# A change to a kernel

A Trainium2 kernel in raw Bass. Each change is traced through the code before it is run; then its result is given, and at the end why.

## The inputs

The reference program's inputs, by name, type and shape:

~~~text
L0_attn_x: float32 [8, 512, 128]
L0_attn_W_DKV: float32 [128, 32]
L0_attn_W_UK: float32 [32, 128]
L0_attn_W_UV: float32 [32, 128]
L0_attn_W_UQ: float32 [128, 128]
L0_attn_W_O: float32 [128, 128]
L0_ffn_w_gate: float32 [352, 128]
L0_ffn_w_up: float32 [352, 128]
L0_ffn_w_down: float32 [128, 352]
L1_attn_qkv_w: float32 [384, 128]
L1_attn_qkv_b: float32 [384]
L1_attn_out_w: float32 [128, 128]
L1_attn_out_b: float32 [128]
L1_attn_decay_alpha: float32 [16]
L1_ffn_Wg: float32 [128, 32]
L1_ffn_W1: float32 [32, 128, 128]
L1_ffn_b1: float32 [32, 128]
L1_ffn_W2: float32 [32, 128, 128]
L1_ffn_b2: float32 [32, 128]
~~~

## The kernel

This version passes the check below. Parts that the changes do not touch are left out, as marked.

~~~python
from contextlib import ExitStack
import numpy as np
import concourse.bass as bass
from concourse import mybir
F32 = mybir.dt.float32
BF16 = mybir.dt.bfloat16
I32 = mybir.dt.int32
ALU = mybir.AluOpType
ACT = mybir.ActivationFunctionType
AX = mybir.AxisListType.X
P = 128
D = 128
SEQS = 8
T = 512
NT = T // P
TILES = SEQS * NT
HEADS = 16
# ... lines 18 to 22 left out
EXPERTS = 32
SLOT_TILES = 96
HALF = HEADS // 2
GROUP = 4
STEP_GROUPS = 3
# ... lines 28 to 37 stand in the diff
K_PARTS = (0, 1, 2, 0, 1, 0)
PRODUCT_ROWS = len(Q_PARTS) * HD
# ... lines 40 to 60 left out
def value_groups(layer):
    units = score_units(layer)[1]
# ... lines 63 to 78 left out
def script(k):
# ... lines 80 to 84 left out
    side = []
# ... lines 86 to 100 left out
    if routed_sequence(k) is not None:
        side += [("R", 0), ("R", 1), ("R", 2), ("R", 3), ("RN", 0), ("R", 4)]
        if routed_sequence(k) == SEQS - 1:
# ... lines 104 to 111 stand in the diff
    n_slots = max(len(units_a), 1)
    next_a = 0
# ... lines 114 to 139 left out
class Counts:
# ... lines 141 to 144 left out
    def at(self, k):
        return self.c[k]
MISC = ("PJ", "PN", "V", "MT", "OT", "ONT", "WO", "EX", "EH", "EY", "XT", "LG", "RN", "TE", "CT", "CB")
class Net:
    def __init__(self, nc, ins, out):
        self.nc, self.ins, self.out = nc, ins, out
        self.ctx = ExitStack()
    def sb(self, name, shape, dt=F32, ctx=None):
        return (ctx or self.ctx).enter_context(self.nc.sbuf_tensor(name, shape, dt))
    def pb(self, name, shape, dt=F32, ctx=None):
        return (ctx or self.ctx).enter_context(self.nc.psum_tensor(name, shape, dt))
    def sem(self, name, ctx=None):
        return (ctx or self.ctx).enter_context(self.nc.semaphore(name))
    def dram(self, name, shape, dt=F32):
        return self.nc.dram_tensor(name, shape, dt, kind="Internal").ap()
def load_constants(n, f):
    nc, I = n.nc, n.ins
    n.x = n.sb("x", [P, TILES, D])
    n.ident = n.sb("ident", [P, P])
# ... lines 164 to 168 left out
    n.zeros = n.sb("zeros", [P, T])
    n.ones_b = n.sb("ones_b", [P, P], BF16)
    n.upper = n.sb("upper", [P, P], BF16)
    n.xnT_dram = n.dram("xnT_dram", (SEQS, D, T))
# ... lines 173 to 181 stand in the diff
    n.memset_sem = n.sem("ones_set")
    n.Q = n.sb("Q", [ROWS, 4, HALF, T], BF16)
# ... lines 184 to 188 left out
    A = HEADS + 1
# ... lines 190 to 195 left out
    w_zeroed, w_loaded = n.sem("w_zeroed", f), n.sem("w_loaded", f)
    with ExitStack() as k, nc.Block() as block:
# ... lines 198 to 213 left out
        def _(sp):
            sp.dma_start(raw[:, 0:1], I["alpha_rows"]).then_inc(loaded, 16)
            sp.dma_start(raw[:, 1:A], I["alpha_all"]).then_inc(loaded, 16)
            sp.dma_start(pat[:], I["c_qpat"]).then_inc(loaded, 16)
            sp.dma_start(n.ident[:], I["c_ident"]).then_inc(n.x_sem, 16)
            for s in range(4):
                sp.dma_start(n.x[:, 8 * s:8 * s + 8, :], x_v[:, 8 * s:8 * s + 8, :]).then_inc(n.x_sem, 16)
# ... lines 221 to 225 left out
            for s, name in enumerate(("L0_ffn_w_gate", "L0_ffn_w_up")):
                for q in range(FFC):
                    m = P if q < 2 else rem
# ... lines 229 to 238 stand in the diff
                             (n.dist, "c_dist"), (n.upper, "c_upper")):
                pool.dma_start(dst[:], I[src]).then_inc(n.const_sem, 16)
        @block.vector
        def _(dve):
# ... lines 243 to 250 left out
            def then(ins):
                nonlocal step
                ins.then_inc(v, 1)
                step += 1
                dve.wait_ge(v, step)
# ... lines 256 to 277 left out
def quant_scales(dve, v, am, sc, rs, sem, base):
    dve.tensor_reduce(am, v, AX, ALU.max, apply_absolute_value=True).then_inc(sem, 1)
    dve.wait_ge(sem, base + 1)
    dve.tensor_scalar(sc, am, 1.0 / 6.0, 1e-12, ALU.mult, ALU.max).then_inc(sem, 1)
    dve.wait_ge(sem, base + 2)
    dve.reciprocal(rs, sc).then_inc(sem, 1)
def quant_grid(dve, v, rs, x, unit, sem, base):
    dve.wait_ge(sem, base + 3)
    dve.tensor_tensor(blocks(x), blocks(v), bc(rs, BLK), ALU.mult).then_inc(sem, 1)
    dve.wait_ge(sem, base + 4)
    dve.tensor_scalar(unit.bitcast(I32), x.bitcast(I32), EXPONENT, None, ALU.bitwise_and).then_inc(sem, 1)
    dve.wait_ge(sem, base + 5)
    dve.tensor_scalar(unit, unit, 1.0, ROUND_HALVES, ALU.max, ALU.mult).then_inc(sem, 1)
    dve.wait_ge(sem, base + 6)
    dve.tensor_tensor(x, x, unit, ALU.add).then_inc(sem, 1)
# ... lines 293 to 334 left out
    nc, I = n.nc, n.ins
# ... lines 336 to 384 left out
    for it in (-2, -1, 0, 1):
        iteration(it, 0)
    with engine.Fori(0, 2) as g:
        for it in (2, 3):
            iteration(it, g)
    for it in range(6, SEQS + 1):
        iteration(it, 0)
def ffn(n):
    nc = n.nc
    HW = NT * FF
    with ExitStack() as c:
# ... lines 396 to 414 left out
        S = {x: n.sem("ffn_" + x, c) for x in (
            "normed", "xn_turned", "xn_kept", "x_grid", "x_q", "xq_turned", "xq_kept", "gate_up", "silu",
            "h_ready", "h_grid", "h_q", "hq_turned", "hq_kept", "down", "added")}
        stored = [n.sem(f"ffn_xnT_stored{p}", c) for p in range(2)]
        slots_zeroed = n.sem("slots_zeroed", c)
        rem = FF - 2 * P
        with nc.Block() as block:
# ... lines 422 to 430 stand in the diff
                        sp.wait_ge(S["xn_kept"], b + 1)
                        sp.dma_start(n.xnT_dram[bass.ds(b, 1)].rearrange("o d t -> d (o t)"),
                                     xnT[:, p, :]).then_inc(stored[p], 16)
# ... lines 434 to 440 stand in the diff
                    base = QUANT_STEPS * b
# ... lines 442 to 445 left out
                def scale(w, b, p, turned):
# ... lines 447 to 449 left out
                    dve.tensor_tensor(blocks(buf[w + "t"][:, p]), blocks(buf[w + "n"][:]),
                                      bc(buf[w + "sc"][:], BLK), ALU.mult).then_inc(S[w + "_q"], 1)
                def sx(b, p):
                    if not (isinstance(b, int) and b < 2):
                        dve.wait_ge(S["xn_turned"], b - 1)
                    for i in range(NT):
                        tile = b * NT + i
                        dve.tensor_scalar(buf["xv"][:, p, i * D:(i + 1) * D],
                                          n.x[:, bass.ds(tile, 1), :].rearrange("p o k -> p (o k)"),
                                          n.mean[:, bass.ds(tile, 1)], n.rstd[:, bass.ds(tile, 1)],
                                          ALU.subtract, ALU.mult).then_inc(S["normed"], 1)
# ... lines 461 to 468 left out
                def multiply(b, p, tiles):
                    for i in tiles:
                        dve.wait_ge(S["silu"], NT * b + i + 1)
                        dve.tensor_tensor(buf["hv"][:, p, i * FF:(i + 1) * FF], ps_u[:, i % 2, 0:FF],
                                          silu[:, i % 2, :], ALU.mult).then_inc(S["h_ready"], 1)
# ... lines 474 to 477 left out
                def s10(b, p):
                    dve.wait_ge(S["down"], b + 1)
                    xv = n.x[:, bass.ds(b * NT, NT), :]
                    dve.tensor_tensor(xv, ps_d[:], xv, ALU.add).then_inc(S["added"], 1)
                run_ffn_steps(dve, [(0, sh), (1, sm), (0, sh_rest), (1, sm_rest), (2, sx), (-1, s10)])
                dve.wait_ge(S["added"], SEQS)
# ... lines 484 to 565 left out
def load_attention_weights(n, sp, layer):
    I, a = n.ins, n.aw[layer]
# ... lines 568 to 581 left out
    for dst, src in loads:
        sp.dma_start(dst, src).then_inc(n.aw_loaded[layer], 16)
# ... lines 584 to 597 left out
def attention(n):
    nc, I = n.nc, n.ins
    with ExitStack() as c:
        L = "a_"
# ... lines 602 to 618 left out
        psM = n.pb(L + "psM", [P, T], ctx=c)
        scr = n.dram(L + "stack", (2, 2, HEADS, PRODUCT_ROWS, T), BF16)
        a_ready = n.sem(L + "scores_for_max_ready", c)
        a_free = n.sem(L + "maxima_taken", c)
# ... lines 623 to 626 left out
        misc_free = n.sem(L + "misc_read", c)
# ... lines 628 to 636 left out
        xn1 = n.sb("xn1", [P, NT, D], ctx=c)
        xnT1 = n.sb("xnT1", [P, T], ctx=c)
        stats = n.sb("ln_stats", [P, NT, 6], ctx=c)
# ... lines 640 to 646 stand in the diff
            return Counts([sum(x[0] in kinds for x in scripts[k]) for k in range(STEPS)])
        nA, nB, nM, nO = counts("A"), counts("B"), counts(*MISC), counts("OC")
# ... lines 649 to 654 left out
        def misc_index(k, pos):
            return nM.at(k) + sum(x[0] in MISC for x in scripts[k][:pos])
        def find_misc(k, what):
            return misc_index(k, scripts[k].index(what))
# ... lines 659 to 661 left out
            return 32 * loads(half) + (16 if layer_of(half) == 1 else 0)
# ... lines 663 to 689 stand in the diff
                                         "slots_ready", "tile_experts_ready"))
# ... lines 691 to 704 stand in the diff
                def load_xnT(b):
                    src = n.xnT_dram if b < SEQS else n.xnT1_dram
                    sp.dma_start(xnT[:, b % 2, :], src[b % SEQS:b % SEQS + 1].rearrange("o d t -> d (o t)")
# ... lines 708 to 732 left out
                def load_weights(e, first_tile):
                    for t in range(GROUP):
                        x = sp.value_load(n.tile_expert[0:1, first_tile + t:first_tile + t + 1], min_val=0, max_val=EXPERTS - 1)
                        sp.dma_start(ew[:, e, t, :], I["expert_w"][bass.ds(x, 1)].rearrange("o d h -> d (o h)")
# ... lines 737 to 742 stand in the diff
                    if k == 0:
                        load_xnT(1)
                    for pos, (what, arg) in enumerate(scripts[k]):
# ... lines 746 to 754 left out
                        elif what == "MT":
                            sp.wait_ge(misc_free, misc_index(k, pos) + 1)
# ... lines 757 to 760 left out
                            if k % 2 == 0 and k // 2 + 1 < 2 * SEQS:
                                if k // 2 + 1 >= SEQS:
                                    sp.wait_ge(xnT1_stored, 16 * (k // 2 + 2 - SEQS))
# ... lines 764 to 774 stand in the diff
                            sp.dma_start(n.xnT1_dram[b:b + 1].rearrange("o d t -> d (o t)"), xnT1[:]).then_inc(xnT1_stored, 16)
                    if k + 2 < HALVES:
                        if k >= 2:
                            sp.wait_ge(b_ready, nB.at(k + 1))
# ... lines 779 to 781 left out
                        if LAYER_HALVES <= k + 2 < LAYER_HALVES + 4:
                            load_bias_rows(k + 2)
# ... lines 784 to 797 stand in the diff
                    step(k)
                sp.wait_ge(misc_free, nM.at(STEPS))
                store_x(SEQS - 1, SEQS)
                sp.wait_ge(out_stored, 16 * SEQS)
            @block.tensor
            def _(pe):
# ... lines 804 to 809 left out
                def step(k):
                    t = k % 2
                    for pos, (what, arg) in enumerate(scripts[k]):
                        if what in MISC:
                            idx = misc_index(k, pos)
                            if idx:
                                pe.wait_ge(misc_free, idx)
# ... lines 817 to 843 left out
                        elif what == "MT":
                            pe.wait_ge(max_split, 4 * nMT.at(k) + 4)
# ... lines 846 to 859 left out
                        elif what == "RN":
# ... lines 861 to 866 left out
                            for i in range(NT):
                                m = pe.matmul(psM[:, NT * E:(NT + 1) * E], n.ones_b[:], flat[:, i * E:(i + 1) * E],
                                              start=(i == 0), stop=(i == NT - 1))
# ... lines 870 to 876 stand in the diff
                                pe.wait_ge(combined, SEQS)
                            for i in range(NT):
                                m = pe.transpose(psM[0:E, i * P:(i + 1) * P], combine[:, arg * NT + i, :], n.ident[:])
                            m.then_inc(misc_ready, 1)
                        elif what == "CB":
                            for i in range(NT):
                                m = pe.matmul(psM[:, i * D:(i + 1) * D], ct[:, i * P:(i + 1) * P], n.b2[:], start=True, stop=True)
                            m.then_inc(misc_ready, 1)
# ... lines 885 to 891 stand in the diff
                            for i in range(GROUP):
                                m = pe.matmul(psM[:, i * P:(i + 1) * P], ew[:, arg, i, 0:D], xT[:, arg, i * P:(i + 1) * P],
# ... lines 894 to 900 left out
                        elif what == "A":
# ... lines 902 to 908 left out
                            if u >= 2:
                                pe.wait_ge(a_free, u - 1)
# ... lines 911 to 935 left out
                        elif what == "PV":
                            layer = layer_of(k - 2)
                            members = value_groups(layer)[arg]
                            if arg == 0 and nO.at(k):
                                pe.wait_ge(o_copied, nO.at(k))
                            pe.wait_ge(p_ready, nB.at(k) + members[-1] + 1)
# ... lines 942 to 972 left out
            def _(act):
                def project(k, pos, b, arg):
                    layer = b // SEQS
                    act.wait_ge(misc_ready, misc_index(k, pos) + 1)
                    if arg == "C":
                        act.activation(ckv[:, b % 2, :], psM[0:LATENT, :], ACT.Copy).then_inc(misc_free, 1)
# ... lines 979 to 989 left out
                    act.activation(parts[:, s, 0, :], psM[:], f, bias=bias, scale=scale).then_inc(misc_free, 1)
                def step(k):
# ... lines 992 to 995 left out
                    for pos, (what, arg) in enumerate(scripts[k]):
                        if what in ("PJ", "PN"):
                            project(k, pos, 0 if what == "PJ" else k // 2 + 1, arg)
                        elif what == "MT":
                            act.wait_ge(misc_ready, misc_index(k, pos) + 1)
                            if k > 2:
                                act.wait_ge(max_loaded[(k - 3) % 4], 48 * loads(k - 3))
                            act.activation(mparts[:, (k - 1) % 2, :], psM[0:3 * HALF, :], ACT.Copy).then_inc(misc_free, 1)
# ... lines 1004 to 1012 left out
                        elif what == "OC":
                            act.wait_ge(pv_done, nPV.at(k + 1))
# ... lines 1015 to 1018 left out
                        elif what == "XT":
                            act.wait_ge(misc_ready, misc_index(k, pos) + 1)
                            if finished(k):
                                act.wait_ge(xnT1_stored, 16 * finished(k))
                            act.activation(xnT1[:], psM[:], ACT.Copy).then_inc(misc_free, 1)
# ... lines 1024 to 1026 left out
                        elif what == "R" and arg == 3:
                            act.wait_ge(gap_ready, routed_sequence(k) + 1)
# ... lines 1029 to 1036 stand in the diff
                            act.wait_ge(misc_ready, misc_index(k, pos) + 1)
                            for i in range(GROUP):
                                m = act.activation(hT[:, arg, i * P:(i + 1) * P], psM[:, i * P:(i + 1) * P], ACT.Gelu,
                                                   bias=ew[:, arg, i, 2 * D:2 * D + 1])
                            m.then_inc(misc_free, 1)
                        elif what == "ONT":
                            act.wait_ge(misc_ready, misc_index(k, pos) + 1)
                            act.activation(ONT[:], psM[:], ACT.Copy).then_inc(misc_free, 1)
# ... lines 1045 to 1047 left out
            def _(dve):
                chained = 0
                def then(ins):
                    nonlocal chained
                    ins.then_inc(chain, 1)
                    chained += 1
                    dve.wait_ge(chain, chained)
# ... lines 1055 to 1061 left out
                def route(b, stage):
# ... lines 1063 to 1066 left out
                    if stage == 0:
                        then(dve.tensor_reduce(mx, logits[:], AX, ALU.max))
                        dve.tensor_tensor(pr[:], logits[:], bc(mx, E), ALU.subtract).then_inc(shifted, 1)
# ... lines 1070 to 1077 left out
                    elif stage == 3:
                        find_top(top2, id2, hot_b[1])
                        dve.tensor_tensor(count[:], hot_b[0], hot_b[1], ALU.add).then_inc(count_ready, 1)
                        dve.tensor_tensor(dif, top2, top1, ALU.subtract).then_inc(gap_ready, 1)
                    elif stage == 4:
# ... lines 1083 to 1088 left out
                        dve.tensor_tensor(combine[:, tiles, :], eq[:], pr[:], ALU.add).then_inc(combined, 1)
                def place(stage):
                    if stage == 0:
# ... lines 1092 to 1094 left out
                        then(dve.tensor_copy(ends[0][:], nt[:]))
                        for at, d in enumerate((1, 2, 4, 8, 16)):
# ... lines 1097 to 1103 stand in the diff
                        then(dve.tensor_scalar(first[:], first[:], float(P), None, ALU.mult))
                        then(dve.tensor_tensor(before[:], before[:], first[:].unsqueeze(1).broadcast_to([P, TILES, E]), ALU.add))
                    else:
                        j = stage - 1
# ... lines 1108 to 1120 stand in the diff
                    dve.tensor_tensor(f, f, msplit[:, :, 0, :], ALU.subtract).then_inc(max_split, 1)
                    dve.wait_ge(max_split, base + 2)
# ... lines 1123 to 1125 left out
                def step(k):
                    for pos, (what, arg) in enumerate(scripts[k]):
                        if what == "A":
# ... lines 1129 to 1132 left out
                            dve.wait_ge(a_ready, u + 1)
                            src = psA[:, u % 2, :, 0:w] if T // w == 1 else \
# ... lines 1135 to 1144 stand in the diff
                                dve.wait_ge(misc_ready, find_misc(k - 1, ("MT", 0)) + 1)
                            split_max(maxes[:, (k - 1) % 2], 4 * nMT.at(k))
                        elif what == "LS":
                            b = finished(k)
                            base = 12 * b
                            dve.wait_ge(misc_free, find_misc(k, ("WO", 0)) + 1)
# ... lines 1151 to 1153 left out
                            dve.tensor_tensor(mean[:], stats[:, :, 1], stats[:, :, 4], ALU.add).then_inc(ln_step, 1)
                            dve.tensor_tensor(dm[:], stats[:, :, 1], stats[:, :, 4], ALU.subtract).then_inc(ln_step, 1)
                            dve.tensor_tensor(m2[:], stats[:, :, 2], stats[:, :, 5], ALU.add).then_inc(ln_step, 1)
                            dve.wait_ge(ln_step, base + 7)
                            dve.tensor_scalar(mean[:], mean[:], 0.5, None, ALU.mult).then_inc(ln_step, 1)
                            dve.tensor_tensor(dm[:], dm[:], dm[:], ALU.mult).then_inc(ln_step, 1)
                            dve.wait_ge(ln_step, base + 9)
                            dve.scalar_tensor_tensor(m2[:], dm[:], float(P // 4), m2[:], ALU.mult, ALU.add).then_inc(ln_step, 1)
                            dve.wait_ge(ln_step, base + 10)
                            dve.tensor_scalar(m2[:], m2[:], 1.0 / D, EPS, ALU.mult, ALU.add).then_inc(ln_step, 1)
                        elif what == "LN":
# ... lines 1165 to 1168 left out
                            if b:
                                dve.wait_ge(xn_copied, b)
# ... lines 1171 to 1174 left out
                        elif what == "LG":
                            dve.wait_ge(misc_ready, misc_index(k, pos) + 1)
                            dve.tensor_copy(logits[:], psM[:, 0:NT * E].rearrange("p (i e) -> p i e", e=E)).then_inc(misc_free, 1)
                        elif what == "R":
                            if arg == 0:
                                dve.wait_ge(misc_free, find_misc(k - 1, ("LG", 0)) + 1)
                            route(routed_sequence(k), arg)
                        elif what == "RN":
                            b = routed_sequence(k)
                            dve.wait_ge(misc_ready, misc_index(k, pos) + 1)
# ... lines 1185 to 1187 left out
                            dve.tensor_tensor(run[:], psM[:, NT * E:(NT + 1) * E], run[:], ALU.add).then_inc(misc_free, 1)
                            dve.wait_ge(misc_free, misc_index(k, pos) + 1)
                        elif what == "F":
# ... lines 1191 to 1197 stand in the diff
                            dve.tensor_tensor(xv, psM[:].rearrange("p (i d) -> p i d", d=D), xv, ALU.add).then_inc(misc_free, 1)
                        elif what == "EX":
                            dve.wait_ge(misc_ready, misc_index(k, pos) + 1)
# ... lines 1201 to 1207 stand in the diff
                                dve.wait_ge(pv_done, nPV.at(k))
                            src = psM[:].rearrange("p (i r j d) -> p i r j d", i=NT, r=4, j=4)
                            for r in range(4):
                                m = dve.tensor_copy(V[:, (k // 2) % 2, :, r, :, HD * r:HD * (r + 1)], src[:, :, r])
                            m.then_inc(misc_free, 1)
                        elif what == "OT":
                            dve.wait_ge(misc_ready, misc_index(k, pos) + 1)
                            o = psM[:].rearrange("p (m w) -> p m w", w=32)
                            den, val = 16 * (1 - arg), 16 * arg
                            dve.reciprocal(rden[:, arg], o[:, :, den:den + 2]).then_inc(den_ready, 1)
                            dve.wait_ge(den_ready, ot_index(k, pos) + 1)
# ... lines 1219 to 1223 left out
                            ).then_inc(misc_free, 1)
                        elif what == "WO":
                            dve.wait_ge(misc_ready, misc_index(k, pos) + 1)
                            if k == STEPS - 1:
                                dve.wait_ge(added, 2 * TILES)
# ... lines 1229 to 1238 stand in the diff
                for k in range(STEPS):
                    step(k)
# ... lines 1241 to 1261 stand in the diff
                    pool.tensor_tensor(parts3[1], f, n.zeros[0:f.shape[0], :], ALU.add).then_inc(split_step, 1)
                    pool.wait_ge(split_step, base + 2)
                    pool.tensor_tensor(parts3[2], f, parts3[1], ALU.subtract).then_inc(done, 1)
                def step(k):
                    splits = nQK.at(k)
                    for pos, (what, arg) in enumerate(scripts[k]):
                        if what in ("PJ", "PN") and arg != "C":
                            pool.wait_ge(misc_free, misc_index(k, pos) + 1)
                            s = "QK".index(arg)
                            split(qkf[:, s, :], [parts[:, s, x, :] for x in range(3)], 2 * splits, parts_ready)
                            splits += 1
# ... lines 1273 to 1300 stand in the diff
    n = Net(nc, ins, out)
    with n.ctx:
        n.mean = n.sb("mean", [P, TILES])
        n.rstd = n.sb("rstd", [P, TILES])
        with ExitStack() as f:
            load_constants(n, f)
# ... lines 1307 to 1317 stand in the diff
          'L0_ffn_w_gate', 'L0_ffn_w_up', 'L0_ffn_w_down', 'L1_attn_qkv_w', 'L1_attn_qkv_b',
          'L1_attn_out_w', 'L1_attn_out_b', 'L1_attn_decay_alpha', 'L1_ffn_Wg', 'L1_ffn_W1', 'L1_ffn_b1',
          'L1_ffn_W2', 'L1_ffn_b2']
def const_arrays():
# ... lines 1322 to 1331 left out
    for kt in range(NT):
        sign = np.sign(t // P - kt)
# ... lines 1334 to 1339 stand in the diff
        "c_mask_k": np.where(up.T, NEG, 0).astype(np.float32),
        "c_dist": -np.abs(i[:, None] - i[None, :]).astype(np.float32),
        "c_upper": up.astype(np.float32),
# ... lines 1343 to 1349 stand in the diff
    from concourse.bass_utils import run_bass_kernel_spmd
    a = {k: np.ascontiguousarray(inputs[k]) for k in INPUTS}
# ... lines 1352 to 1360 left out
    ins = {k: nc.dram_tensor("in_" + k, v.shape, mybir.dt.from_np(v.dtype), kind="ExternalInput").ap()
# ... lines 1362 to 1366 left out
~~~

## The check

Each version is built for the chip and then run in the instruction-level simulator with its race detector on. The run must end, and the outputs must be finite and agree with the reference within bounds. A version can fail by a data race, a semaphore race, a deadlock, NaN or inf, wrong values, a read of memory that it has not written, or a refusal by the build. The simulator fills memory that was never written with NaN and refuses most reads of bytes that still belong to an earlier tile. The race detector takes semaphore waits and drains, with what follows from them, as order. Queue order serves between TensorE's matmuls and transposes, except in the row-tile case below; on another engine it does not order a compute instruction's write after an earlier compute instruction's read, whatever the distance. It also counts as data races, when nothing orders them, two engines on one PSUM bank and 32-partition quadrant, reads included; two matmuls from different row tiles of one tiling mode into one bank and quadrant; and two Pool instructions in which different Q7 cores both read or both write the same 16 partitions, the cores being counted from each operand's start partition. A wait on an engine's compute instruction covers its earlier compute instructions. Most reads of SBUF or PSUM bytes last written under another tensor's name are refused, padding included.

## Change 1, to the kernel above

~~~diff
--- before.py
+++ after.py
@@ -28,10 +28,11 @@
 LAYER_HALVES = 2 * SEQS
 HALVES = 2 * LAYER_HALVES
 STEPS = HALVES + 2
-EXPERT_STEPS = range(LAYER_HALVES + 6, LAYER_HALVES + 14)
-AFTER = EXPERT_STEPS[-1] + 1
+SCATTER_STEPS = range(LAYER_HALVES + 4, LAYER_HALVES + 8)
+EXPERT_STEPS = range(LAYER_HALVES + 8, LAYER_HALVES + 16)
 assert SLOT_TILES == STEP_GROUPS * GROUP * len(EXPERT_STEPS)
-LOAD_TILES = SLOT_TILES + STEP_GROUPS * GROUP
+ROW = D + 1
+NO_TOKEN = 2 * TILES * P
 EPS = 1e-5
 SCALE = float(1.0 / np.sqrt(np.float32(HD)))
 Q_PARTS = (0, 0, 0, 1, 1, 2)
@@ -104,8 +105,9 @@
             side += [("F", 0), ("TE", 0), ("F", 1), ("F", 2)]
     if k in EXPERT_STEPS:
         side += [(what, e) for what in ("EX", "EH", "EY") for e in range(STEP_GROUPS)]
-    if k in (AFTER, AFTER + 1):
-        side += [(what, b) for b in range(4 * (k - AFTER), 4 * (k - AFTER) + 4) for what in ("CT", "CB")]
+    if k in SCATTER_STEPS[1:3]:
+        first = 4 * (k - SCATTER_STEPS[1])
+        side += [(what, b) for b in range(first, first + 4) for what in ("CT", "CB")]
     done_b = 0
     groups = value_groups(layer_of(k - 2)) if units_b else []
     due = 0
@@ -173,9 +175,10 @@
     n.wg = n.sb("wg", [P, EXPERTS])
     n.b2 = n.sb("b2", [EXPERTS, D])
     n.expert = n.sb("expert", [P, EXPERTS])
-    n.slot_tile = n.sb("slot_tile", [LOAD_TILES, 1])
-    n.xs_dram = n.dram("xs", (LOAD_TILES * P, D))
-    n.ys_dram = n.dram("ys", (SLOT_TILES * P, D))
+    n.slot_tile = n.sb("slot_tile", [SLOT_TILES, 1])
+    n.xs_dram = n.dram("xs", (SLOT_TILES * P, ROW))
+    n.y_dram = n.dram("y", (NO_TOKEN + P, D))
+    n.row_id = n.sb("row_id", [P, 2, TILES], I32)
     n.xnT1_dram = n.dram("xnT1_dram", (SEQS, D, T))
     n.const_sem = n.sem("constants_loaded")
     n.x_sem = n.sem("x_loaded")
@@ -229,10 +232,11 @@
                     sp.dma_start(w[0:m, (s * FFC + q) * D:(s * FFC + q + 1) * D],
                                  I[name][q * P:q * P + m, :]).then_inc(w_loaded, 16)
             sp.dma_start(w[:, 2 * FFC * D:], I["L0_ffn_w_down"]).then_inc(w_loaded, 16)
-            for dst, name in ((n.wg, "L1_ffn_Wg"), (n.b2, "L1_ffn_b2"), (n.expert, "c_expert"), (n.slot_tile, "c_slot_tile")):
+            for dst, name in ((n.wg, "L1_ffn_Wg"), (n.b2, "L1_ffn_b2"), (n.expert, "c_expert"), (n.slot_tile, "c_slot_tile"),
+                              (n.row_id, "c_row_id")):
                 sp.dma_start(dst[:], I[name]).then_inc(n.x_sem, 16)
             sp.wait_ge(w_loaded, 16 * 7)
-            sp.wait_ge(n.x_sem, 16 * 9)
+            sp.wait_ge(n.x_sem, 16 * 10)
         @block.gpsimd
         def _(pool):
             for dst, src in ((n.identb, "c_ident"), (n.mask_q, "c_mask_q"), (n.mask_k, "c_mask_k"),
@@ -422,9 +426,8 @@
             @block.sync
             def _(sp):
                 weights = load_attention_weights(n, sp, 0)
-                for s in range(LOAD_TILES // NT):
-                    sp.dma_start(n.xs_dram[s * NT * P:(s + 1) * NT * P].rearrange("(t p) d -> p t d", p=P),
-                                 n.zeros[:].rearrange("p (t d) -> p t d", d=D)).then_inc(slots_zeroed, 16)
+                for s in range(SLOT_TILES // NT):
+                    sp.dma_start(n.xs_dram[s * NT * P:(s + 1) * NT * P], n.ins["c_no_token"]).then_inc(slots_zeroed, 16)
                 with sp.Fori(0, SEQS // 2) as g:
                     for p in range(2):
                         b = 2 * g + p
@@ -434,7 +437,7 @@
                 for p in range(2):
                     sp.wait_ge(stored[p], 16 * SEQS // 2)
                 sp.wait_ge(n.aw_loaded[0], weights)
-                sp.wait_ge(slots_zeroed, 16 * (LOAD_TILES // NT))
+                sp.wait_ge(slots_zeroed, 16 * (SLOT_TILES // NT))
             @block.vector
             def _(dve):
                 def quantise(w, b, p):
@@ -640,7 +643,8 @@
         mean, dm, m2, sd, rstd = (n.sb("ln_" + x, [P, NT], ctx=c) for x in ("mean", "dm", "m2", "sd", "rstd"))
         ln_step, sd_ready, xn_ready, xnT1_stored, eyes, bias_scaled, xn_copied = (
             n.sem(x, c) for x in ("ln_step", "sd_ready", "xn_ready", "xnT1_stored", "alpha_eyes", "bias_scaled", "xn_copied"))
-        xn_all = n.slots_flat[:, 0:TILES * D].rearrange("p (t d) -> p t d", d=D)
+        xn_all = n.slots_flat[:, 0:TILES * ROW].rearrange("p (t d) -> p t d", d=ROW)
+        ids = n.slots_flat[:, 0:TILES * ROW].bitcast(I32).rearrange("p (t d) -> p t d", d=ROW)[:, :, D]
         units = [score_units(x) for x in range(2)]
         scripts = [script(k) for k in range(STEPS)]
         def counts(*kinds):
@@ -663,27 +667,30 @@
         def finished(k):
             return (k - 4) // 2 if k % 2 == 0 else 2 * SEQS - 1
         G3 = STEP_GROUPS
-        xs = n.slots_flat[:, 0:G3 * GROUP * D].rearrange("p (e t d) -> p e t d", e=G3, t=GROUP)
+        xs = n.slots_flat[:, 0:G3 * GROUP * ROW].rearrange("p (e t d) -> p e t d", e=G3, t=GROUP)
+        xs_id = n.slots_flat[:, 0:G3 * GROUP * ROW].bitcast(I32).rearrange("p (e t d) -> p e t d", e=G3, t=GROUP)
         wsz = 2 * D + 1
-        w0 = G3 * GROUP * D
+        w0 = G3 * GROUP * ROW
         ew = n.slots_flat[:, w0:w0 + G3 * GROUP * wsz].rearrange("p (e t h) -> p e t h", e=G3, t=GROUP)
         x0 = w0 + G3 * GROUP * wsz
+        assert x0 + G3 * GROUP * P <= n.slots_flat.shape[1]
         xT = n.slots_flat[:, x0:x0 + G3 * GROUP * P].rearrange("p (e t) -> p e t", e=G3)
         hT, ys = xT, xs
-        got = n.slots_flat[:, 0:16 * 2 * D].rearrange("p (s j d) -> p s j d", j=2, d=D)
+        got = n.slots_flat[:, 0:4 * 2 * NT * D].rearrange("p (q j i d) -> p q j i d", q=4, j=2, i=NT)
         E = EXPERTS
         logits, pr, eq = (n.sb("r_" + x, [P, NT, E], ctx=c) for x in ("logits", "pr", "eq"))
         count = n.sb("r_count", [P, NT, E], BF16, ctx=c)
         small = n.sb("r_small", [P, 9, NT], ctx=c)
-        combine, before, work = (n.sb("r_" + x, [P, TILES, E], ctx=c) for x in ("combine", "before", "work"))
+        combine, before = (n.sb("r_" + x, [P, TILES, E], ctx=c) for x in ("combine", "before"))
         slot_sum = n.sb("r_slot_sum", [P, 2, TILES], ctx=c)
-        tail = TILES * D
+        tail = TILES * ROW
         hot = [n.slots_flat[:, tail + j * TILES * E // 2:tail + (j + 1) * TILES * E // 2].bitcast(BF16)
                .rearrange("p (t e) -> p t e", e=E) for j in range(2)]
+        work = n.slots_flat[:, tail + TILES * E:tail + 2 * TILES * E].rearrange("p (t e) -> p t e", e=E)
         run, nt, first = (n.sb("r_" + x, [P, E], ctx=c) for x in ("run", "nt", "first"))
         ends = [n.sb(f"r_ends{j}", [P, E], ctx=c) for j in range(2)]
-        cmp = n.sb("r_cmp", [LOAD_TILES, E], ctx=c)
-        te = n.sb("r_te", [LOAD_TILES, 1], ctx=c)
+        cmp = n.sb("r_cmp", [SLOT_TILES, E], ctx=c)
+        te = n.sb("r_te", [SLOT_TILES, 1], ctx=c)
         ct = n.slots_flat[0:E, tail:tail + T]
         chain, shifted, acted, gap_ready, count_ready, combined, slots_ready, te_ready = (
             n.sem("r_" + x, c) for x in ("chain", "shifted", "acted", "gap_ready", "count_ready", "combined",
@@ -691,14 +698,14 @@
         placed = n.sem("slots_filled", c)
         xs_loaded = [n.sem(f"slots_loaded{e}", c) for e in range(G3)]
         w_loaded = [n.sem(f"expert_loaded{e}", c) for e in range(G3)]
-        ys_stored = [n.sem(f"results_stored{e}", c) for e in range(G3)]
-        gathered = [n.sem(f"gathered{q}", c) for q in range(4)]
+        results_sent = [n.sem(f"results_sent{e}", c) for e in range(G3)]
+        ids_set = n.sem("row_ids_set", c)
+        results_loaded = [n.sem(f"results_loaded{q}", c) for q in range(4)]
         added = n.sem("choices_added", c)
         out_stored = n.sem("out_stored", c)
         out_v = n.out.rearrange("b (i p) d -> p (b i) d", p=P)
         def expert_round(k):
             return k - EXPERT_STEPS[0] + 1
-        ROUTED = 5 + 2 * (SEQS - 1)
         with nc.Block() as block:
             @block.sync
             def _(sp):
@@ -737,6 +744,11 @@
                                      ).then_inc(w_loaded[e], 16)
                 def slot_rows(dram, group):
                     return dram.rearrange("(g t p) d -> g p t d", t=GROUP, p=P)[group]
+                def load_results(b):
+                    for j in range(2):
+                        row = (j * TILES + b * NT) * P
+                        sp.dma_start(got[:, b % 4, j], n.y_dram[row:row + T].rearrange("(i p) d -> p i d", p=P)
+                                     ).then_inc(results_loaded[b % 4], 16)
                 def store_x(b0, b1):
                     sp.dma_start(out_v[:, b0 * NT:b1 * NT, :], n.x[:, b0 * NT:b1 * NT, :]).then_inc(out_stored, 16)
                 def step(k):
@@ -764,11 +776,11 @@
                                 load_xnT(k // 2 + 1)
                         elif what == "EY":
                             group = STEP_GROUPS * (k - EXPERT_STEPS[0]) + arg
-                            sp.wait_ge(misc_free, misc_index(k, pos) + 1)
-                            sp.dma_start(slot_rows(n.ys_dram, group), ys[:, arg]).then_inc(ys_stored[arg], 16)
-                            load_weights(arg, (group + STEP_GROUPS) * GROUP)
-                            sp.wait_ge(ys_stored[arg], 16 * expert_round(k))
-                            sp.dma_start(xs[:, arg], slot_rows(n.xs_dram, group + STEP_GROUPS)).then_inc(xs_loaded[arg], 16)
+                            if k != EXPERT_STEPS[-1]:
+                                sp.wait_ge(misc_free, misc_index(k, pos) + 1)
+                                load_weights(arg, (group + STEP_GROUPS) * GROUP)
+                                sp.wait_ge(results_sent[arg], 16 * GROUP * expert_round(k))
+                                sp.dma_start(xs[:, arg], slot_rows(n.xs_dram, group + STEP_GROUPS)).then_inc(xs_loaded[arg], 16)
                         elif what == "XT":
                             sp.wait_ge(misc_free, misc_index(k, pos) + 1)
                             b = finished(k)
@@ -784,14 +796,20 @@
                     if k == 3:
                         load_attention_weights(n, sp, 1)
                     if k == EXPERT_STEPS[0] - 1:
-                        sp.wait_ge(misc_free, find_misc(ROUTED, ("TE", 0)) + 1)
+                        sp.wait_ge(misc_free, find_misc(SCATTER_STEPS[2], ("CB", SEQS - 1)) + 1)
                         sp.wait_ge(placed, 16 * 2 * TILES)
                         for e in range(STEP_GROUPS):
                             sp.dma_start(xs[:, e], slot_rows(n.xs_dram, e)).then_inc(xs_loaded[e], 16)
                             load_weights(e, e * GROUP)
                     if k == HALVES:
-                        sp.wait_ge(added, 2 * TILES)
-                        for b in range(0, SEQS - 1):
+                        for e in range(STEP_GROUPS):
+                            sp.wait_ge(results_sent[e], 16 * GROUP * len(EXPERT_STEPS))
+                        for b in range(4):
+                            load_results(b)
+                        for b in range(SEQS - 1):
+                            sp.wait_ge(added, 2 * NT * (b + 1))
+                            if b < 4:
+                                load_results(b + 4)
                             store_x(b, b + 1)
                 load_xnT(0)
                 for k in range(STEPS):
@@ -870,7 +888,7 @@
                             m.then_inc(misc_ready, 1)
                         elif what == "TE":
                             pe.wait_ge(te_ready, 1)
-                            pe.matmul(psM[0:1, 0:LOAD_TILES], te[:], n.ident[0:LOAD_TILES, 0:LOAD_TILES],
+                            pe.matmul(psM[0:1, 0:SLOT_TILES], te[:], n.ident[0:SLOT_TILES, 0:SLOT_TILES],
                                       start=True, stop=True).then_inc(misc_ready, 1)
                         elif what == "CT":
                             if arg == 0:
@@ -885,7 +903,7 @@
                         elif what == "EX":
                             pe.wait_ge(xs_loaded[arg], 16 * expert_round(k))
                             for i in range(GROUP):
-                                m = pe.transpose(psM[:, i * P:(i + 1) * P], xs[:, arg, i, :], n.ident[:])
+                                m = pe.transpose(psM[:, i * P:(i + 1) * P], xs[:, arg, i, 0:D], n.ident[:])
                             m.then_inc(misc_ready, 1)
                         elif what == "EH":
                             pe.wait_ge(w_loaded[arg], 16 * GROUP * expert_round(k))
@@ -1029,8 +1047,7 @@
                             act.activation(small[:, 6, :], small[:, 6, :], ACT.Exp).then_inc(acted, 1)
                         elif what == "CT":
                             if arg == 0:
-                                for e in range(STEP_GROUPS):
-                                    act.wait_ge(w_loaded[e], 16 * GROUP * (len(EXPERT_STEPS) + 1))
+                                act.wait_ge(slots_ready, 2)
                             act.wait_ge(misc_ready, misc_index(k, pos) + 1)
                             act.activation(ct, psM[0:E, :], ACT.Copy).then_inc(misc_free, 1)
                         elif what == "EH":
@@ -1097,7 +1114,7 @@
                             src, dst = ends[at % 2], ends[1 - at % 2]
                             dve.tensor_copy(dst[:, 0:d], src[:, 0:d])
                             then(dve.tensor_tensor(dst[:, d:], src[:, d:], src[:, :E - d], ALU.add))
-                        then(dve.tensor_scalar(cmp[:], ends[1][0:LOAD_TILES, :], n.slot_tile[:], None, ALU.is_le))
+                        then(dve.tensor_scalar(cmp[:], ends[1][0:SLOT_TILES, :], n.slot_tile[:], None, ALU.is_le))
                         then(dve.tensor_reduce(te[:], cmp[:], AX, ALU.add))
                         dve.tensor_scalar(te[:], te[:], float(E - 1), None, ALU.min).then_inc(te_ready, 1)
                         then(dve.tensor_tensor(first[:], ends[1][:], nt[:], ALU.subtract))
@@ -1108,13 +1125,15 @@
                         then(dve.tensor_tensor(work[:], before[:], hot[j], ALU.mult))
                         then(dve.tensor_reduce(slot_sum[:, j, :], work[:], AX, ALU.add))
                         dve.tensor_copy(n.slots[:, j, :], slot_sum[:, j, :]).then_inc(slots_ready, 1)
-                def add_choices(t):
-                    dve.wait_ge(gathered[t // 4 % 4], 128 * (t // 16 + 1))
+                def add_choices(b):
+                    dve.wait_ge(results_loaded[b % 4], 32 * (b // 4 + 1))
                     for j in range(2):
-                        if j:
-                            dve.wait_ge(added, 2 * t + 1)
-                        dve.scalar_tensor_tensor(n.x[:, t, :], got[:, t % 16, j, :], n.weights[:, j, t:t + 1],
-                                                 n.x[:, t, :], ALU.mult, ALU.add).then_inc(added, 1)
+                        for i in range(NT):
+                            t = b * NT + i
+                            if j:
+                                dve.wait_ge(added, 2 * NT * b + i + 1)
+                            dve.scalar_tensor_tensor(n.x[:, t, :], got[:, b % 4, j, i, :], n.weights[:, j, t:t + 1],
+                                                     n.x[:, t, :], ALU.mult, ALU.add).then_inc(added, 1)
                 def split_max(f, base):
                     dve.tensor_copy(msplit[:, :, 0, :], f).then_inc(max_split, 1)
                     dve.wait_ge(max_split, base + 1)
@@ -1135,10 +1154,6 @@
                                 psA[:, u % 2].rearrange("p b (x w) -> p (b x) w", w=w)
                             dve.tensor_reduce(maxes[:, k % 2, i, heads[0]:heads[0] + len(heads)], src, AX,
                                               ALU.max, negate=True).then_inc(a_free, 1)
-                            if k == AFTER + 1:
-                                if arg == 0:
-                                    dve.wait_ge(misc_free, nM.at(k))
-                                add_choices(arg)
                         elif what == "MT":
                             dve.wait_ge(a_free, nA.at(k))
                             if k > 1:
@@ -1191,7 +1206,7 @@
                             place(arg)
                         elif what == "TE":
                             dve.wait_ge(misc_ready, misc_index(k, pos) + 1)
-                            dve.tensor_copy(n.tile_expert[:], psM[0:1, 0:LOAD_TILES]).then_inc(misc_free, 1)
+                            dve.tensor_copy(n.tile_expert[:], psM[0:1, 0:SLOT_TILES]).then_inc(misc_free, 1)
                         elif what == "CB":
                             dve.wait_ge(misc_ready, misc_index(k, pos) + 1)
                             xv = n.x[:, arg * NT:(arg + 1) * NT, :]
@@ -1201,7 +1216,7 @@
                             dve.tensor_copy(xT[:, arg], psM[:]).then_inc(misc_free, 1)
                         elif what == "EY":
                             dve.wait_ge(misc_ready, misc_index(k, pos) + 1)
-                            dve.tensor_copy(ys[:, arg].rearrange("p t d -> p (t d)"), psM[:]).then_inc(misc_free, 1)
+                            dve.tensor_copy(ys[:, arg, :, 0:D], psM[:].rearrange("p (t d) -> p t d", d=D)).then_inc(misc_free, 1)
                         elif what == "V":
                             dve.wait_ge(misc_ready, misc_index(k, pos) + 1)
                             if k > 2:
@@ -1229,10 +1244,10 @@
                             b = finished(k) % SEQS
                             xv = n.x[:, b * NT:(b + 1) * NT, :]
                             dve.tensor_tensor(xv, psM[:].rearrange("p (i d) -> p i d", i=NT), xv, ALU.add).then_inc(misc_free, 1)
-                    if k == HALVES:
+                    if k >= HALVES:
                         dve.wait_ge(misc_free, nM.at(k + 1))
-                        for t in range(16, TILES):
-                            add_choices(t)
+                        for b in range(4 * (k - HALVES), 4 * (k - HALVES) + 4):
+                            add_choices(b)
                 dve.memset(run[:], 0.0).then_inc(chain, 1)
                 chained += 1
                 dve.wait_ge(chain, chained)
@@ -1241,21 +1256,19 @@
                 dve.wait_ge(misc_free, nM.at(STEPS))
             @block.gpsimd
             def _(pool):
-                placements = [(j, t) for j in range(2) for t in range(TILES)]
-                def scatter(from_, to):
-                    for j, t in placements[from_:to]:
+                def scatter(index):
+                    j, t = index // TILES, index % TILES
+                    pool.indirect_dma_start(
+                        out=n.xs_dram, out_offset=bass.IndirectOffsetOnAxis(ap=n.slots[:, j, t:t + 1], axis=0),
+                        in_=n.slots_flat[:, t * ROW:(t + 1) * ROW], in_offset=None).then_inc(placed, 16)
+                def set_ids(j):
+                    pool.tensor_copy(ids, n.row_id[:, j, :]).then_inc(ids_set, 1)
+                    pool.wait_ge(ids_set, j + 1)
+                def send_results(e):
+                    for i in range(GROUP):
                         pool.indirect_dma_start(
-                            out=n.xs_dram, out_offset=bass.IndirectOffsetOnAxis(ap=n.slots[:, j, t:t + 1], axis=0),
-                            in_=n.slots_flat[:, t * D:(t + 1) * D], in_offset=None).then_inc(placed, 16)
-                def gather(t0):
-                    for t in range(t0, t0 + 16):
-                        if t >= 16 and t % 4 == 0:
-                            pool.wait_ge(added, 2 * (t - 12))
-                        for j in range(2):
-                            pool.indirect_dma_start(
-                                out=got[:, t % 16, j, :], out_offset=None, in_=n.ys_dram,
-                                in_offset=bass.IndirectOffsetOnAxis(ap=n.slots[:, j, t:t + 1], axis=0)
-                            ).then_inc(gathered[t // 4 % 4], 16)
+                            out=n.y_dram, out_offset=bass.IndirectOffsetOnAxis(ap=xs_id[:, e, i, D:ROW], axis=0),
+                            in_=ys[:, e, i, 0:D], in_offset=None).then_inc(results_sent[e], 16)
                 def split(f, parts3, base, done):
                     pool.tensor_tensor(f, f, parts3[0], ALU.subtract).then_inc(split_step, 1)
                     pool.wait_ge(split_step, base + 1)
@@ -1273,28 +1286,25 @@
                         elif what == "LN":
                             b = finished(k)
                             pool.wait_ge(xn_ready, b + 1)
-                            pool.tensor_tensor(xn_all[:, b * NT:(b + 1) * NT, :], xn1[:],
+                            pool.tensor_tensor(xn_all[:, b * NT:(b + 1) * NT, 0:D], xn1[:],
                                                n.zeros[:].rearrange("p (i d) -> p i d", d=D), ALU.add).then_inc(xn_copied, 1)
+                        elif what == "A" and k in SCATTER_STEPS:
+                            index = len(units[1][0]) * (k - SCATTER_STEPS[0]) + arg
+                            if index % TILES == 0:
+                                pool.wait_ge(xn_copied, SEQS)
+                                if index:
+                                    pool.wait_ge(placed, 16 * TILES)
+                                set_ids(index // TILES)
+                                pool.wait_ge(slots_ready, index // TILES + 1)
+                            pool.wait_ge(a_free, nA.at(k) + arg)
+                            scatter(index)
+                        elif what == "EY":
+                            pool.wait_ge(misc_free, misc_index(k, pos) + 1)
+                            send_results(arg)
                     if 1 <= k <= 3:
                         pool.tensor_tensor(
                             n.alpha_eye[:, :, k - 1, :], n.ident[:].unsqueeze(1).broadcast_to([P, HEADS, P]),
                             n.alpha_parts[:, k - 1, 1:].unsqueeze(2).broadcast_to([P, HEADS, P]), ALU.mult).then_inc(eyes, 1)
-                    if k == ROUTED:
-                        pool.wait_ge(xn_copied, SEQS)
-                        pool.wait_ge(slots_ready, 1)
-                        scatter(0, 28)
-                    elif k == ROUTED + 1:
-                        scatter(28, 32)
-                        pool.wait_ge(slots_ready, 2)
-                        scatter(32, 64)
-                    elif k in (AFTER, AFTER + 1):
-                        if k == AFTER:
-                            pool.wait_ge(slots_ready, 2)
-                            for e in range(STEP_GROUPS):
-                                pool.wait_ge(ys_stored[e], 16 * len(EXPERT_STEPS))
-                                pool.wait_ge(xs_loaded[e], 16 * (len(EXPERT_STEPS) + 1))
-                                pool.wait_ge(w_loaded[e], 16 * GROUP * (len(EXPERT_STEPS) + 1))
-                        gather(16 * (k - AFTER))
                 for k in range(STEPS):
                     step(k)
 def program(nc, ins, out):
@@ -1307,11 +1317,11 @@
             layernorm_stats(n, 0)
             ffn(n)
         allocate_attention_weights(n, None, 1)
-        n.slots_flat = n.sb("slots_flat", [P, STEP_GROUPS * GROUP * (2 * D + 2 * D + 1)])
+        n.slots_flat = n.sb("slots_flat", [P, TILES * ROW + 2 * TILES * EXPERTS])
         n.alpha_eye = n.sb("alpha_eye", [P, HEADS, 3, P], BF16)
         n.slots = n.sb("slots", [P, 2, TILES], I32)
         n.weights = n.sb("weights", [P, 2, TILES])
-        n.tile_expert = n.sb("tile_expert", [1, LOAD_TILES], I32)
+        n.tile_expert = n.sb("tile_expert", [1, SLOT_TILES], I32)
         prepare_values(n)
         attention(n)
 INPUTS = ['L0_attn_x', 'L0_attn_W_DKV', 'L0_attn_W_UK', 'L0_attn_W_UV', 'L0_attn_W_UQ', 'L0_attn_W_O',
@@ -1334,6 +1344,8 @@
         pat[:, kt, 0] = sign
         pat[:, kt, 1] = -sign * (t - P * kt)
     up = (i[:, None] < i[None, :])
+    no_token = np.zeros((T, ROW), np.int32)
+    no_token[:, D] = NO_TOKEN + np.arange(T) % P
     return {
         "c_ident": np.eye(P, dtype=np.float32),
         "c_mask_q": np.where(up, NEG, 0).astype(np.float32),
@@ -1343,7 +1355,9 @@
         "c_krows": rows,
         "c_qpat": pat.reshape(P, T),
         "c_expert": np.broadcast_to(np.arange(EXPERTS, dtype=np.float32) - 2 * EXPERTS, (P, EXPERTS)).copy(),
-        "c_slot_tile": np.arange(LOAD_TILES, dtype=np.float32).reshape(LOAD_TILES, 1),
+        "c_row_id": (i[:, None, None] + P * np.arange(TILES) + TILES * P * np.arange(2)[:, None]).astype(np.int32),
+        "c_no_token": no_token.view(np.float32),
+        "c_slot_tile": np.arange(SLOT_TILES, dtype=np.float32).reshape(SLOT_TILES, 1),
     }
 def kernel(**inputs):
     import concourse.bacc as bacc
~~~

### Trace

1. Hunks, in order.
- Constants: SCATTER_STEPS = 20..23, EXPERT_STEPS = 24..31, ROW = 129, NO_TOKEN = 8192. AFTER and LOAD_TILES go.
- script: CT/CB move to steps 21 and 22, four sequences each.
- load_constants: slot_tile [96,1], xs_dram (12288,129), y_dram (8320,128), row_id [P,2,32] I32. x_sem total is 10 transfers.
- ffn: xs_dram is initialised from c_no_token in 24 DMAs on slots_zeroed.
- attention buffers: xn_all pitch becomes 129. New views are ids, xs_id, got [P,4,2,4,128], and work inside slots_flat.
- Semaphores: results_sent[3], ids_set and results_loaded[4] replace ys_stored and gathered.
- SP: load_results, an EY reload guarded by results_sent, a new wait before the first slot load, and result loads at k = 32.
- PE: TE width 96, EX reads 0:D. ACT: CT waits slots_ready 2.
- DVE: add_choices works per sequence, is removed from "A", and runs at the end of steps 32 and 33. EY writes 0:D.
- Pool: one scatter per "A" unit, set_ids, send_results at EY.
- program and const_arrays: sizes and new inputs.

2. Constants. STEPS = 34, HALVES = 32. SLOT_TILES = 96 = 3*4*8, so the assertion holds. x_sem counts ident 1, x 4 and the list 5, which is 10. `sp.wait_ge(n.x_sem, 16 * 10)` agrees.

3. Space in slots_flat. Width is 32*129 + 2*32*32 = 6176. xs takes 12*129 = 1548, ew takes 12*257 = 3084 and ends at 4632, and xT takes 1536 and ends at 6168. The new assertion holds. hot occupies 4128..5152, work 5152..6176, ct 4128..4640, got 0..4096. slots_flat grows by 20 floats while the separate work tensor of 1024 floats goes, so there is no pressure on SBUF from these two.

4. Can ct overwrite live hot data? ct covers hot[0]. ACT does `act.wait_ge(slots_ready, 2)`, and place(2) increments it the second time, after the hot[0] product and the hot[1] product. Both reads are covered. The CT copies after the first follow the preceding CB matmul through misc_ready.

5. Scatter. The old "A" hook used arg as t = 0..15 with the remaining tiles starting at 16, so layer 1 has 16 units. Indices are 0..15 at k = 20, 16..31 at 21, 32..47 at 22 and 48..63 at 23, giving 64. At index 0 Pool waits xn_copied 8, writes ids, waits ids_set 1 and then slots_ready 1. At index 32 it waits placed 512. Only 32 DMAs have been issued by then, so 512 means all have landed, and set_ids(1) does not race with their reads. `a_free` at nA.at(k)+arg asks only for earlier units, so no cycle arises there.

6. Ids. row_id is p + 128t + 4096j, at most 8191, exact even through fp32. The column at offset 128 of each 129-wide row is written by ids only, since LN writes 0:D. Padding rows get 8192 + s%128 from c_no_token, whose other words are zero. load_results starts at (j*32 + 4b)*128, which matches the id formula.

7. First slot loads at the end of SP step 23. They wait for CB 7, which step 22 holds (first = 4, so 4..7), and for placed 1024. ew overlaps ct, whose last reader is the CB 7 matmul. Its misc_free increment closes that.

8. Expert rounds. The DVE EY copy leaves column D intact. Pool waits EY's misc_free, then sends four DMAs reading ys and xs_id. SP waits results_sent[e] at 64*round before reloading xs. Round 1 asks 64 and round 7 asks 448, and the next four sends need the reload, so no wait can be met by later increments. The last round has no reload. PE's xs_loaded waits reach 16*8, supplied by one initial load and seven reloads.

9. Do two sends touch the same DRAM bytes? Inside one DMA the padding rows are distinct, being 8192 + p. Different padded tiles do write the same rows 8192 + p with nothing between the four DMAs of a group. No one reads those rows. This is a possible write-write race; the indirect addresses are data-dependent and the printed lines do not show how it is judged. The Trainium skill's page on DMA says nothing orders separate DMAs except the completion semaphore, so the doubt stays open.

10. Result loads at k = 32. SP waits results_sent 512 on each e, which covers the last reads of xs, ew and ys below column 4096. It loads b = 0..3, then per b waits `added` at 8(b+1) and loads b+4. DVE waits results_loaded[b%4] at 32, then 64. Reuse of got is ordered by `added`.

11. DVE additions by hand. Each sequence makes 8 increments of `added`. `if k >= HALVES:` with `range(4 * (k - HALVES), 4 * (k - HALVES) + 4)` runs b = 0..3 at the end of step 32, bringing `added` to 32. It runs b = 4..7 at the end of step 33, to reach 64. Both blocks stand after the loop over scripts[k].

12. Who waits on `added`? The WO branch of DVE, outside every hunk, reads:
`if k == STEPS - 1:` / `dve.wait_ge(added, 2 * TILES)`.
STEPS - 1 = 33 and 2*TILES = 64. Previously step 32 added tiles 16..31 and brought the count to 64 before step 33. Now DVE enters step 33 with 32, and the missing 32 increments are DVE's own instructions placed after this WO. Does any other engine increment `added`? The only printed increment is in add_choices, called only by DVE.

13. Is there a WO in step 33? The part of script that would say so is left out. finished(k) gives (k-4)//2 for even k, so sequence 15 would need k = 34, which does not exist; odd k yields 2*SEQS-1 = 15, made for the last step. The WO guard itself names STEPS - 1. Sequence 7 of layer 1 must therefore receive its output projection in step 33. The old hunk line numbers (the WO context starts at `b = finished(k) % SEQS`) also confirm that the guard's two lines are not edited.

14. Consequence. DVE blocks at WO of step 33 with added = 32, needing 64. SP, in step 32, passes added 8, 16, 24 and 32 for b = 0..3, then waits for 40 at b = 4 and also blocks. No engine can raise the value, on any schedule.

15. Remaining places. The final store_x(7, 8) waits only misc_free nM.at(STEPS), which no longer covers the additions for b = 7; a race would lie there, but SP never arrives. TE with 96 columns fits a bank, and EX takes [P,128] operands, both legal.

16. Weighing. The overlapping padding rows come earlier in the run but are only a possible report. The self-wait of DVE on `added` is certain from the counts. The forecast is that the run stops in step 33 with DVE waiting for 64 and SP for 40: a deadlock.

Verdict before the run: it deadlocks (chance of passing: 3 in 100).

### Result

The version failed with a data race.

~~~text
RaceCondition: Single-core race (core 0)
WRITE(y) without proper synchronization with prior op WRITE(y) that updates results_sent0 to 32, but this WRITE only waited on results_sent0 >= 0. Both are SDMA packets (numbered per (queue, engine) ring, over the whole run, in the order their producers registered them): prior is packet #74 on SWDGE queue 0 (qPoolDynamic) engine 8; current is packet #76 on SWDGE queue 0 (qPoolDynamic) engine 8: same ring (engine 8), but no packet from #74 up to (not including) #76 carries DMB or WB, and a bit on the later packet itself orders nothing before it. Remedy: DMB or WB on the earlier packet (or one b [cut]
Prior Instruction I-19205 :  PL DMACopy out=[dt.float32@y_set:[[128, 8320], [1, 128]]] in=[dt.float32@slots_flat_set+129:[[6176, 128], [1, 128]], dt.int32@slots_flat_set+257:[[6176, 128], [1, 1]], R[Pool_last_index_19203]] queue=qPoolDynamic mode=Copy oob_is_err=True cce_op=AluOpType.bypass single_packet=False ant_dge_precooked=False  update:S[results_sent0]+=16
Current Instruction I-19211 :  PL DMACopy out=[dt.float32@y_set:[[128, 8320], [1, 128]]] in=[dt.float32@slots_flat_set+387:[[6176, 128], [1, 128]], dt.int32@slots_flat_set+515:[[6176, 128], [1, 1]], R[Pool_last_index_19209]] queue=qPoolDynamic mode=Copy oob_is_err=True cce_op=AluOpType.bypass single_packet=False ant_dge_precooked=False  update:S[results_sent0]+=16
~~~

## Trying a fix

Step 9 found it: I-19205 (packet #74, tile i=1, results_sent0 to 32) and I-19211 (#76, i=3) both write padding rows 8192 + p of y. Each slot needs its own row, without waits between sends. Steps 12 and 15 also name two slips on `added`, mended here.

~~~diff
--- before.py
+++ after.py
@@ -178,5 +178,5 @@
     n.slot_tile = n.sb("slot_tile", [SLOT_TILES, 1])
     n.xs_dram = n.dram("xs", (SLOT_TILES * P, ROW))
-    n.y_dram = n.dram("y", (NO_TOKEN + P, D))
+    n.y_dram = n.dram("y", (NO_TOKEN + SLOT_TILES * P, D))
     n.row_id = n.sb("row_id", [P, 2, TILES], I32)
     n.xnT1_dram = n.dram("xnT1_dram", (SEQS, D, T))
@@ -428,5 +428,6 @@
                 weights = load_attention_weights(n, sp, 0)
                 for s in range(SLOT_TILES // NT):
-                    sp.dma_start(n.xs_dram[s * NT * P:(s + 1) * NT * P], n.ins["c_no_token"]).then_inc(slots_zeroed, 16)
+                    sp.dma_start(n.xs_dram[s * NT * P:(s + 1) * NT * P],
+                                 n.ins["c_no_token"][s * NT * P:(s + 1) * NT * P]).then_inc(slots_zeroed, 16)
                 with sp.Fori(0, SEQS // 2) as g:
                     for p in range(2):
@@ -816,4 +817,5 @@
                     step(k)
                 sp.wait_ge(misc_free, nM.at(STEPS))
+                sp.wait_ge(added, 2 * TILES)
                 store_x(SEQS - 1, SEQS)
                 sp.wait_ge(out_stored, 16 * SEQS)
@@ -1240,6 +1242,4 @@
                         elif what == "WO":
                             dve.wait_ge(misc_ready, misc_index(k, pos) + 1)
-                            if k == STEPS - 1:
-                                dve.wait_ge(added, 2 * TILES)
                             b = finished(k) % SEQS
                             xv = n.x[:, b * NT:(b + 1) * NT, :]
@@ -1345,6 +1345,6 @@
         pat[:, kt, 1] = -sign * (t - P * kt)
     up = (i[:, None] < i[None, :])
-    no_token = np.zeros((T, ROW), np.int32)
-    no_token[:, D] = NO_TOKEN + np.arange(T) % P
+    no_token = np.zeros((SLOT_TILES * P, ROW), np.int32)
+    no_token[:, D] = NO_TOKEN + np.arange(SLOT_TILES * P)
     return {
         "c_ident": np.eye(P, dtype=np.float32),
~~~

Padding ids become 8192..20479, one per slot, and y grows to 20480 rows, so no two sends share a row. Without its wait for 64, WO of step 33 runs before the last additions, which wait for all misc_free counts; the final store now waits for added 64. The risks are a left-out SP action in step 33, now held behind added 56, and a third hidden fault. Neither shows in the printed lines, so a pass is likely. Chance of passing: 80 in 100.

The patched version passed the check.

The pass confirms that the padded sends no longer collide. The patched version was not run on a chip. The patch cures the fault by making the destinations disjoint, without added waits between sends. It costs 12160 more rows of `y` and a longer `c_no_token`. The two `added` hunks were not tested alone, so the deadlock is not proven. "Each slot needs its own row" is too strong even without waits between sends: dump rows need to be distinct only within one round of twelve sends, because the waits on `results_sent` before the reloads order one round before the next.

## Why change 1 failed

Two DMA writes must go to different DRAM bytes or be ordered, here by a completion wait between them. The message states that the ring does not order them, and the Trainium skill's DMA page agrees.

The overlap does not depend on the input. 2 * 32 * 128 = 8192 of 12288 slots are filled, so 4096 stay padding over 128 dump rows, on average 32 per row in only 8 rounds. Some round must send one row more than once, and no wait on `results_sent` stands between the sends of a round.

Before the change no padding row was shared: each group of results was stored at its own rows of `n.ys_dram`, by slot number.

By the code only the checker objects: `load_results` reads rows up to 8191, so whichever dump write lands last is never read.

The trace in hindsight. Step 9 found the exact overlap, "Different padded tiles do write the same rows 8192 + p with nothing between the four DMAs of a group", then left it open as data-dependent. It assumed that unread bytes and indirect addresses might escape the detector. The check fails a version for a data race, names semaphore waits and drains as order, and states no exception for unread rows or indirect addresses. The count of 4096 padding slots shows that the overlap occurs for any routing.

Step 16 ranked it below the deadlock by calling it "only a possible report". It is met in the expert steps, which begin at 24, while the `added` wait belongs to step 33.

The second fault, steps 11 to 14, was not run. The counts support it: DVE would wait for 64 with `added` at 32, provided step 33 holds a WO, as the guard indicates. The patched version drops that guard. The additions of step 33 follow the WO on DVE and wait for `nM.at(k + 1)`, the full count, so they are ordered after its write of `n.x`. The race of step 15 is answered by the new `sp.wait_ge(added, 2 * TILES)` before the last store.

To carry over. When a scatter sends padding to dummy rows, check that the dummy rows are distinct across all DMAs that no semaphore orders, not just within one DMA. Count the padding slots to see whether a repeat is certain, and rank it by the step where it is met.
